# A change to a kernel

A Trainium2 kernel in Tile for eight cores. Each change is traced through the code before it is run; then its result is given, and at the end why.

## The inputs

From the reference program:

~~~python
kernel_name = 'mk_seq_postln_d1_jaxref_r8_5bcde5'
_drawn_inputs = setup_float32
def setup_float32(seed: int=0):
    np.random.seed(seed)
    _w = jnp.asarray
    def _L0_attn_setup():
        import jax, jax.numpy as jnp
        import numpy as np
        HEADS = 64
        DIM_HEAD = 64
        SCALE = DIM_HEAD ** (-0.5)
        EPS = 1e-06
        key = jax.random.key(0)
        ks = jax.random.split(key, 6)
        b, s, dim = (2, 512, 128)
        inner = HEADS * DIM_HEAD
        std = 0.02
        return {'x': jax.random.normal(ks[0], (b, s, dim), dtype=jnp.float32), 'Wq': jax.random.normal(ks[1], (dim, inner), dtype=jnp.float32) * std, 'Wk': jax.random.normal(ks[2], (dim, inner), dtype=jnp.float32) * std, 'Wv': jax.random.normal(ks[3], (dim, inner), dtype=jnp.float32) * std, 'Wo': jax.random.normal(ks[4], (inner, dim), dtype=jnp.float32) * std, 'bo': jnp.zeros((dim,), dtype=jnp.float32)}
    _L0_attn_in = _L0_attn_setup()
    def _L0_ffn_setup():
        import jax, jax.numpy as jnp
        import numpy as np
        BLOCK = 16
        _GRID = jnp.array([0.0, 0.5, 1.0, 1.5, 2.0, 3.0, 4.0, 6.0], dtype=jnp.float32)
        _MID = jnp.array([0.25, 0.75, 1.25, 1.75, 2.5, 3.5, 5.0], dtype=jnp.float32)
        def fp4_quant_dequant(x):
            shape = x.shape
            xb = x.reshape(shape[:-1] + (shape[-1] // BLOCK, BLOCK))
            scale = jnp.max(jnp.abs(xb), axis=-1, keepdims=True) / 6.0
            scale = jnp.maximum(scale, jnp.float32(1e-12))
            xn = xb / scale
            idx = jnp.searchsorted(_MID, jnp.abs(xn))
            q = _GRID[idx] * jnp.sign(xn) * scale
            return q.reshape(shape)
        def fp4_linear(x, w):
            xq = fp4_quant_dequant(x)
            wq = fp4_quant_dequant(w)
            return jnp.einsum('bsk,nk->bsn', xq, wq)
        key = jax.random.key(0)
        k1, k2, k3, k4 = jax.random.split(key, 4)
        H, I = (128, 352)
        x = jax.random.normal(k1, (4, 512, H), dtype=jnp.float32)
        w_gate = jax.random.normal(k2, (I, H), dtype=jnp.float32) * 0.02
        w_up = jax.random.normal(k3, (I, H), dtype=jnp.float32) * 0.02
        w_down = jax.random.normal(k4, (H, I), dtype=jnp.float32) * 0.02
        return {'x': x, 'w_gate': w_gate, 'w_up': w_up, 'w_down': w_down}
    _L0_ffn_in = _L0_ffn_setup()
    _d = {'L0_attn_x': _L0_attn_in['x'], 'L0_attn_Wq': _L0_attn_in['Wq'], 'L0_attn_Wk': _L0_attn_in['Wk'], 'L0_attn_Wv': _L0_attn_in['Wv'], 'L0_attn_Wo': _L0_attn_in['Wo'], 'L0_attn_bo': _L0_attn_in['bo'], 'L0_ffn_w_gate': _L0_ffn_in['w_gate'], 'L0_ffn_w_up': _L0_ffn_in['w_up'], 'L0_ffn_w_down': _L0_ffn_in['w_down']}
    _x0 = _d['L0_attn_x']
    _d['L0_attn_x'] = jax.random.normal(jax.random.fold_in(jax.random.key(0), 1), (32, 256, 128), dtype=_x0.dtype)
    del _x0
    return _d
def setup_float32(seed=0):
    import zlib
    import numpy as np
    out = dict(_drawn_inputs(seed))
    spreads = {'L0_attn_bo': (0.0, 0.1)}
    factors = {'L0_attn_Wk': 5.071, 'L0_ffn_w_gate': 5.777, 'L0_ffn_w_up': 5.683, 'L0_ffn_w_down': 5.703}
    for name, (base, spread) in spreads.items():
        noise = np.random.default_rng([zlib.crc32(name.encode()), seed]).standard_normal(out[name].shape)
        drawn = base * np.exp(spread * noise) if base else spread * noise
        out[name] = jnp.asarray(drawn.astype(out[name].dtype))
    for name, factor in factors.items():
        out[name] = (out[name] * factor).astype(out[name].dtype)
    return out
def setup_inputs():
    return {k: jnp.asarray(v).astype(jnp.bfloat16) for k, v in setup_float32(0).items()}
~~~

## The kernel

This version passes the check below.

~~~python
from contextlib import ExitStack
import concourse.bass as bass
from concourse import masks, mybir
dt = mybir.dt
ACT = mybir.ActivationFunctionType
ALU = mybir.AluOpType
AX = mybir.AxisListType
F32, BF, FH, I32 = dt.float32, dt.bfloat16, dt.float16, dt.int32
NCH = 4
H = 64
GROUPS = [7, 7, 7, 7, 6, 6, 6, 6, 6, 6]
def input_shard_spec():
    return {"L0_attn_x": (("core_a", "core_b", "hbm"), None, None)}
def kernel(tc, ins, outs):
    nc = tc.nc
    ins = {k: v[tuple([slice(None)] * len(v.shape))] for k, v in ins.items()}
    x = ins["L0_attn_x"].flatten_outer_dims()
    out = outs[0][:, :, :].flatten_outer_dims()
    with ExitStack() as st:
        cst = st.enter_context(tc.tile_pool(name="cst", bufs=1))
        big = st.enter_context(tc.tile_pool(name="big", bufs=2))
        wrk = st.enter_context(tc.tile_pool(name="wrk", bufs=2))
        ps = st.enter_context(tc.tile_pool(name="ps", bufs=1, space=bass.MemoryType.PSUM))
        xn = cst.tile([128, NCH, 2, 128], BF, name="xn")
        nc.sync.dma_start(out=xn[:], in_=x.rearrange("(c p u) d -> p c u d", p=128, u=2))
        bo_b = cst.tile([128, 128], BF, name="bo_b")
        nc.scalar.dma_start(out=bo_b[:], in_=ins["L0_attn_bo"].unsqueeze(0).to_broadcast([128, 128]))
        W = {}
        for nm in ("Wk", "Wv", "Wq"):
            W[nm] = cst.tile([128, 4096], BF, name=nm)
            for s in range(4):
                nc.sync.dma_start(out=W[nm][:, s * 1024:(s + 1) * 1024], in_=ins["L0_attn_" + nm][:, s * 1024:(s + 1) * 1024])
        Wo2 = cst.tile([128, 64, 128], BF, name="Wo2")
        wo = ins["L0_attn_Wo"].rearrange("(i j) n -> i j n", i=64)
        nc.sync.dma_start(out=Wo2[0:64], in_=wo)
        nc.sync.dma_start(out=Wo2[64:128], in_=wo)
        wraw = cst.tile([128, 1120], BF, name="wraw")
        nc.gpsimd.memset(wraw[96:128, 256:384], 0.0)
        nc.gpsimd.memset(wraw[96:128, 640:768], 0.0)
        for k, nm in enumerate(("L0_ffn_w_gate", "L0_ffn_w_up")):
            v = wraw[:, k * 384:(k + 1) * 384].rearrange("p (t d) -> p t d", d=128)
            nc.sync.dma_start(out=v[:, 0:2], in_=ins[nm][0:256, :].rearrange("(t p) d -> p t d", p=128))
            nc.sync.dma_start(out=v[0:96, 2], in_=ins[nm][256:352, :])
        nc.sync.dma_start(out=wraw[:, 768:1120], in_=ins["L0_ffn_w_down"][:, :])
        ident = cst.tile([128, 128], BF, name="ident")
        masks.make_identity(nc, ident[:])
        identh = cst.tile([128, 128], FH, name="identh")
        nc.vector.tensor_copy(out=identh[:], in_=ident[:])
        ident64 = cst.tile([128, 128], FH, name="ident64")
        nc.vector.tensor_scalar(out=ident64[:], in0=ident[:], scalar1=1.0 / 64, scalar2=None, op0=ALU.mult)
        xb = cst.tile([128, NCH, 2, 128], F32, name="xb")
        nc.gpsimd.tensor_tensor(out=xb[:], in0=xn[:], in1=bo_b[:].unsqueeze(1).unsqueeze(1).to_broadcast([128, NCH, 2, 128]), op=ALU.add)
        nhalf = cst.tile([128, 2], F32, name="nhalf")
        nc.gpsimd.memset(nhalf[:], -0.5)
        xT = cst.tile([128, NCH, 2, 128], BF, name="xT")
        def xtrans():
            for c in range(NCH):
                tp = ps.tile([128, 2, 128], BF, name="tp", tag="pj", bufs=4)
                for u in range(2):
                    nc.tensor.transpose(tp[:, u], xn[:, c, u], ident[:])
                nc.scalar.copy(out=xT[:, c], in_=tp[:])
        def quant(src, n, outt, tag, eng):
            nb = n // 16
            s3 = src.rearrange("p (b k) -> p b k", k=16)
            am = wrk.tile([128, nb], F32, name="am" + tag, bufs=1 if tag == "w" else 2)
            nc.vector.tensor_reduce(out=am[:], in_=s3, axis=AX.X, op=ALU.max, apply_absolute_value=True)
            sc = wrk.tile([128, nb], F32, name="sc" + tag, bufs=1 if tag == "w" else 2)
            nc.vector.tensor_scalar(out=sc[:], in0=am[:], scalar1=(1.0 + 2.0 ** -22) / 6.0, scalar2=1e-12, op0=ALU.mult, op1=ALU.max)
            rc = wrk.tile([128, nb], F32, name="rc" + tag, bufs=1 if tag == "w" else 2)
            nc.vector.reciprocal(out=rc[:], in_=sc[:])
            v = wrk.tile([128, n], F32, name="v" + tag, tag="qv", bufs=1)
            v3 = v[:].rearrange("p (b k) -> p b k", k=16)
            eng.tensor_tensor(out=v3, in0=s3, in1=rc[:].unsqueeze(2).to_broadcast([128, nb, 16]), op=ALU.mult)
            A = wrk.tile([128, n], F32, name="A" + tag, tag="qP", bufs=1)
            nc.scalar.activation(out=A[:], in_=v[:], func=ACT.Abs, scale=2.0 ** 22 - 4.0)
            t = wrk.tile([128, n], F32, name="t" + tag, tag="qt", bufs=1)
            nc.vector.scalar_tensor_tensor(out=t[:], in0=A[:], scalar=1.5 * 2.0 ** 22, in1=v[:], op0=ALU.max, op1=ALU.subtract)
            nc.vector.scalar_tensor_tensor(out=v[:], in0=A[:], scalar=1.5 * 2.0 ** 22, in1=t[:], op0=ALU.max, op1=ALU.subtract)
            b0 = 0
            for o in outt:
                b1 = b0 + o.shape[-1] // 16
                eng.tensor_tensor(out=o.rearrange("p (b k) -> p b k", k=16), in0=v3[:, b0:b1], in1=sc[:, b0:b1].unsqueeze(2).to_broadcast([128, b1 - b0, 16]), op=ALU.mult)
                b0 = b1
        WT = {}
        def weights():
            wq8 = cst.tile([128, 768], FH, name="wq8")
            wd8 = cst.tile([128, 352], BF, name="wd8")
            quant(wraw[:, 0:384], 384, [wq8[:, 0:384]], "w", nc.gpsimd)
            quant(wraw[:, 384:768], 384, [wq8[:, 384:768]], "w", nc.gpsimd)
            quant(wraw[:, 768:1120], 352, [wd8[:]], "w", nc.gpsimd)
            WT["g"] = cst.tile([128, 384], FH, name="WgT")
            WT["u"] = cst.tile([128, 384], FH, name="WuT")
            WT["d"] = cst.tile([128, 3, 128], BF, name="WdT")
            for k, nm in enumerate("gu"):
                tp = ps.tile([128, 384], FH, name="tpw", tag="pj", bufs=4)
                for t in range(3):
                    nc.tensor.transpose(tp[:, t * 128:(t + 1) * 128], wq8[:, k * 384 + t * 128:k * 384 + (t + 1) * 128], identh[:])
                nc.scalar.copy(out=WT[nm][:], in_=tp[:])
            tp = ps.tile([128, 3, 128], BF, name="tpw", tag="pj", bufs=4)
            for t in range(3):
                m = 128 if t < 2 else 96
                nc.tensor.transpose(tp[:m, t], wd8[:, t * 128:t * 128 + m], ident[:])
            nc.scalar.copy(out=WT["d"][:, 0:2], in_=tp[:, 0:2])
            nc.scalar.copy(out=WT["d"][:96, 2], in_=tp[:96, 2])
        def proj(c, wname, h0):
            pj = ps.tile([128, 4, 128], F32, name="pj", tag="pj", bufs=4)
            for k in range(4):
                w = W[wname][:, (h0 + k) * 64:(h0 + k + 1) * 64]
                for s in range(2):
                    nc.tensor.matmul(pj[64 * s:64 * s + 64, k], lhsT=w, rhs=xT[:, c, :, 64 * s:64 * s + 64], start=True, stop=True)
            return pj
        def ln(z, o, eng_out):
            stt = wrk.tile([128, 2, 6], F32, name="bst")
            mv = wrk.tile([128, 2, 2], F32, name="mv")
            for u in range(2):
                nc.vector.bn_stats(out=stt[:, u], in_=z[:, u])
                nc.vector.bn_aggr(out=mv[:, u], in_=stt[:, u])
            rs = wrk.tile([128, 2], F32, name="rs")
            nc.gpsimd.tensor_scalar(out=rs[:], in0=mv[:, :, 1], scalar1=1e-5, scalar2=None, op0=ALU.add)
            nc.gpsimd.tensor_tensor(out=rs[:], in0=rs[:], in1=nhalf[:], op=ALU.pow)
            for u in range(2):
                nc.vector.tensor_scalar(out=o[:, u], in0=z[:, u], scalar1=mv[:, u, 0:1], scalar2=rs[:, u:u + 1], op0=ALU.subtract, op1=ALU.mult)
        ores = [cst.tile([128, 2, 128], BF, name=f"ores{c}") for c in range(NCH)]
        ST = {}
        KD = {0: set(range(0, 16, 2)), 1: set(range(0, 16, 2)), 2: {0, 2, 4, 7, 9, 11, 13}, 3: {0, 2, 4, 7, 9, 11, 13}}
        VD = {0: set(range(0, 16, 2)), 1: {3, 8, 13}, 2: {5, 10}, 3: {2, 6, 10, 13, 15}}
        QD = {0: set(), 1: set(), 2: set(), 3: set()}
        ATT = [(0, 7), (7, 7), (14, 7), (21, 7), (28, 6), (34, 6), (40, 6), (46, 6), (52, 6), (58, 6)]
        def kunit(c, g):
            if g == 0:
                ST["acc", c] = wrk.tile([128, 4, 128], F32, name="acc", bufs=1)
                ST["accb", c] = wrk.tile([128, 10, 4, 128], FH, name="accb", bufs=1)
            acc, accb = ST["acc", c], ST["accb", c]
            kd = sorted(KD[c])
            pj = proj(c, "Wk", g * 4)
            if g in KD[c]:
                if g == kd[0]:
                    nc.vector.tensor_scalar(out=acc[:], in0=pj[:], scalar1=0.0, scalar2=None, op0=ALU.max)
                else:
                    nc.vector.scalar_tensor_tensor(out=acc[:] if g != kd[-1] else accb[:, 16 - len(kd)], in0=pj[:], scalar=0.0, in1=acc[:], op0=ALU.max, op1=ALU.add)
            else:
                nc.scalar.activation(out=accb[:, g - sum(k < g for k in kd)], in_=pj[:], func=ACT.Relu)
        def ksum(c):
            accb = ST["accb", c]
            kp = ps.tile([128, 128], F32, name="kp", tag="pj", bufs=4)
            n = (17 - len(KD[c])) * 4
            for k in range(n):
                nc.tensor.matmul(kp[:], lhsT=ident64[:], rhs=accb[:, k // 4, k % 4], start=k == 0, stop=k == n - 1)
            ST["ks", c] = wrk.tile([128, 1, 128], FH, name="ks")
            nc.scalar.copy(out=ST["ks", c][:, 0], in_=kp[:])
        def vunit(c, g):
            ks = ST["ks", c]
            if g == 0:
                ST["V", c] = big.tile([128, 65, 128], FH, name="V")
                nc.scalar.copy(out=ST["V", c][:, 64:65], in_=ks[:])
            V = ST["V", c]
            pj = proj(c, "Wv", g * 4)
            vs = V[:, g * 4:(g + 1) * 4]
            if g in VD[c]:
                nc.vector.tensor_tensor(out=vs, in0=pj[:], in1=ks[:].to_broadcast([128, 4, 128]), op=ALU.mult)
            else:
                nc.scalar.copy(out=vs, in_=pj[:])
                nc.gpsimd.tensor_tensor(out=vs, in0=vs, in1=ks[:].to_broadcast([128, 4, 128]), op=ALU.mult)
        def qunit(c, g):
            if g == 0:
                ST["Q", c] = big.tile([128, 128, 64], FH, name="Q")
            pj = proj(c, "Wq", g * 4)
            if g in QD[c]:
                nc.vector.tensor_scalar(out=ST["Q", c][:, :, g * 4:(g + 1) * 4].rearrange("p t h -> p h t"), in0=pj[:], scalar1=0.0, scalar2=None, op0=ALU.max)
            else:
                nc.scalar.activation(out=ST["Q", c][:, :, g * 4:(g + 1) * 4].rearrange("p t h -> p h t"), in_=pj[:], func=ACT.Relu)
        def att(c, gi):
            s0, n = ATT[gi]
            Q, V = ST["Q", c], ST["V", c]
            if gi == 0:
                ST["O", c] = big.tile([128, 64, 2, 64], FH, name="O", bufs=2)
            O = ST["O", c]
            at = ps.tile([128, 2, 512], F32, name="at", tag="at", bufs=2)
            a4 = at[:, :, 0:455].rearrange("p r (n j) -> p r n j", j=65)
            for s in range(n):
                for r in range(2):
                    for u in range(2):
                        tk = u * 64 + s0 + s
                        nc.tensor.matmul(a4[64 * u:64 * u + 64, r, s], lhsT=Q[64 * r:64 * r + 64, tk], rhs=V[64 * r:64 * r + 64, :, tk], start=True, stop=True)
            rc = wrk.tile([128, 2, 7], F32, name="nrm", bufs=4)
            nc.vector.tensor_scalar(out=rc[:, :, :n], in0=a4[:, :, :n, 64], scalar1=8e-6 / 64, scalar2=None, op0=ALU.add)
            nc.vector.reciprocal(out=rc[:, :, :n], in_=rc[:, :, :n])
            nc.vector.tensor_tensor(
                out=O[:].rearrange("p j r s -> p r s j")[:, :, s0:s0 + n, :],
                in0=a4[:, :, :n, 0:64],
                in1=rc[:, :, :n].unsqueeze(3).to_broadcast([128, 2, n, 64]),
                op=ALU.mult)
        def wo(c, b):
            if b == 0:
                ST["y", c] = ps.tile([128, 2, 512], F32, name="y", tag="at", bufs=2)
            y, O = ST["y", c], ST["O", c]
            for j in range(b * 8, b * 8 + 8):
                for r in range(2):
                    for u in range(2):
                        nc.tensor.matmul(y[64 * r:64 * r + 64, u, 0:128], lhsT=O[64 * u:64 * u + 64, j, r], rhs=Wo2[64 * u:64 * u + 64, j], start=j == 0, stop=j == 63)
        def ffn(c):
            y = ST["y", c]
            z = wrk.tile([128, 2, 128], F32, name="z")
            nc.vector.tensor_tensor(out=z[:], in0=y[:, :, 0:128], in1=xb[:, c], op=ALU.add)
            x1 = wrk.tile([128, 2, 128], F32, name="x1")
            ln(z, x1, nc.vector)
            xq = wrk.tile([128, 256], FH, name="xq")
            quant(x1[:].rearrange("p u d -> p (u d)"), 256, [xq[:]], "x", nc.gpsimd)
            yield
            tp = ps.tile([128, 2, 128], FH, name="tpx", tag="pj", bufs=4)
            for u in range(2):
                nc.tensor.transpose(tp[:, u], xq[:, u * 128:(u + 1) * 128], identh[:])
            xqT = wrk.tile([128, 2, 128], FH, name="xqT")
            nc.scalar.copy(out=xqT[:], in_=tp[:])
            yield
            h = wrk.tile([128, 2, 352], F32, name="h", bufs=1)
            for u in range(2):
                gu = ps.tile([128, 2, 512], F32, name="gu", tag="at", bufs=2)
                nc.tensor.matmul(gu[:, 0, 0:352], lhsT=xqT[:, u], rhs=WT["g"][:, 0:352], start=True, stop=True)
                nc.tensor.matmul(gu[:, 1, 0:352], lhsT=xqT[:, u], rhs=WT["u"][:, 0:352], start=True, stop=True)
                sg = wrk.tile([128, 352], F32, name="sg", bufs=1)
                nc.scalar.activation(out=sg[:], in_=gu[:, 0, 0:352], func=ACT.Silu)
                nc.vector.tensor_tensor(out=h[:, u], in0=gu[:, 1, 0:352], in1=sg[:], op=ALU.mult)
            hq = wrk.tile([128, 2, 352], BF, name="hq", bufs=1)
            quant(h[:].rearrange("p u d -> p (u d)"), 704, [hq[:].rearrange("p u d -> p (u d)")], "h", nc.gpsimd)
            yield
            tp = ps.tile([128, 3, 2, 128], BF, name="tph", tag="pj", bufs=4)
            hqT = wrk.tile([128, 3, 2, 128], BF, name="hqT", bufs=1)
            for u in range(2):
                for t in range(3):
                    m = 128 if t < 2 else 96
                    nc.tensor.transpose(tp[:m, t, u], hq[:, u, t * 128:t * 128 + m], ident[:])
            nc.scalar.copy(out=hqT[:, 0:2], in_=tp[:, 0:2])
            nc.scalar.copy(out=hqT[:96, 2], in_=tp[:96, 2])
            yield
            dn = ps.tile([128, 2, 128], F32, name="dn", tag="pj", bufs=4)
            for u in range(2):
                for t in range(3):
                    m = 128 if t < 2 else 96
                    nc.tensor.matmul(dn[:, u], lhsT=hqT[:m, t, u], rhs=WT["d"][:m, t], start=t == 0, stop=t == 2)
            z2 = wrk.tile([128, 2, 128], F32, name="z2", tag="z")
            nc.vector.tensor_tensor(out=z2[:], in0=dn[:], in1=x1[:], op=ALU.add)
            ln(z2, ores[c], nc.vector)
        def merge(*streams):
            ev = []
            for k, (a, b, steps) in enumerate(streams):
                for i, f in enumerate(steps):
                    ev.append((a + i * (b - a) // len(steps), k, i, f))
            for e in sorted(ev, key=lambda e: e[:3]):
                e[3]()
        def K(c):
            return [lambda g=g: kunit(c, g) for g in range(16)]
        def V(c):
            return [lambda g=g: vunit(c, g) for g in range(16)]
        def Q(c):
            return [lambda g=g: qunit(c, g) for g in range(16)]
        def A(c):
            return [lambda g=g: att(c, g) for g in range(10)]
        def Wo(c):
            return [lambda b=b: wo(c, b) for b in range(8)]
        FF = [ffn(c) for c in range(NCH)]
        def F(c, t):
            return (t, t + 1, [lambda: next(FF[c], None)])
        with tc.manual_schedule(engines={mybir.EngineType.PE}):
            xtrans()
            for f in K(0):
                f()
            ksum(0)
            merge((0, 4, K(1)), (1, 6, V(0)), (4, 9, Q(0)), (6, 7, [lambda: ksum(1)]))
            merge((0, 5, A(0)), (0, 4, K(2)), (0, 4, V(1)), (1, 5, Q(1)), (4, 5, [lambda: ksum(2)]), (4, 5, [weights]))
            merge((0, 4, Wo(0)), F(0, 4), (4, 9, A(1)), F(0, 8), F(0, 8), (6, 7, [lambda: ksum(3)]), (0, 4, K(3)), (0, 7, V(2)), (2, 9, Q(2)))
            merge((0, 4, Wo(1)), F(0, 3), F(0, 4), F(1, 4), (4, 9, A(2)), F(1, 8), F(1, 8), (0, 7, V(3)), (1, 9, Q(3)))
            merge((0, 5, A(3)), (0, 4, Wo(2)), F(1, 2), F(1, 3), F(2, 4), F(2, 5), F(2, 5))
            for f in Wo(3):
                f()
            merge(F(3, 0), F(2, 1), F(2, 2), F(3, 3), F(3, 3), F(3, 4), F(3, 5))
            for g in FF:
                next(g, None)
        every = [cst.tile([128, 8, 256], BF, name=f"every{c}") for c in range(NCH)]
        with tc.collective(replica_groups=[list(range(8))], shared_outs=[e[:] for e in every], sems=NCH) as cc:
            for c in range(NCH):
                cc.remote_dma_broadcast_einops(every[c][:], ores[c][:].rearrange("p u d -> p (u d)"), remote_sem=cc.sems[c], repeat="R p f -> S p R f")
            for c in range(NCH):
                cc.wait_inc(cc.sems[c], 16, acquire=[every[c][:]])
        ov = out.rearrange("(r c p u) d -> c p r (u d)", r=8, c=NCH, p=128)
        for c in range(NCH):
            (nc.sync if c % 2 else nc.scalar).dma_start(out=ov[c], in_=every[c][:])
~~~

## The check

Each version is built for the chip and then run in the instruction-level simulator with its race detector on. The run must end, and the outputs must be finite and agree with the reference within bounds. A version can fail by a data race, a semaphore race, a deadlock, NaN or inf, wrong values, a read of memory that it has not written, or a refusal by the build. The simulator fills memory that was never written with NaN and refuses most reads of bytes that still belong to an earlier tile. Tile gives a tile its slot at its first write; tiles of one tag take their slots in the order in which the code first writes them, while other ready work may be reordered; a deadlock over slots is found when the kernel is built.

## Change 1, to the kernel above

~~~diff
--- before.py
+++ after.py
@@ -73,6 +73,7 @@
             eng.tensor_tensor(out=v3, in0=s3, in1=rc[:].unsqueeze(2).to_broadcast([128, nb, 16]), op=ALU.mult)
             A = wrk.tile([128, n], F32, name="A" + tag, tag="qP", bufs=1)
             nc.scalar.activation(out=A[:], in_=v[:], func=ACT.Abs, scale=2.0 ** 22 - 4.0)
+            yield
             t = wrk.tile([128, n], F32, name="t" + tag, tag="qt", bufs=1)
             nc.vector.scalar_tensor_tensor(out=t[:], in0=A[:], scalar=1.5 * 2.0 ** 22, in1=v[:], op0=ALU.max, op1=ALU.subtract)
             nc.vector.scalar_tensor_tensor(out=v[:], in0=A[:], scalar=1.5 * 2.0 ** 22, in1=t[:], op0=ALU.max, op1=ALU.subtract)
@@ -85,9 +86,12 @@
         def weights():
             wq8 = cst.tile([128, 768], FH, name="wq8")
             wd8 = cst.tile([128, 352], BF, name="wd8")
-            quant(wraw[:, 0:384], 384, [wq8[:, 0:384]], "w", nc.gpsimd)
-            quant(wraw[:, 384:768], 384, [wq8[:, 384:768]], "w", nc.gpsimd)
-            quant(wraw[:, 768:1120], 352, [wd8[:]], "w", nc.gpsimd)
+            for i, (k0, k1, o) in enumerate(((0, 384, wq8[:, 0:384]), (384, 768, wq8[:, 384:768]), (768, 1120, wd8[:]))):
+                q = quant(wraw[:, k0:k1], k1 - k0, [o], "w", nc.gpsimd)
+                next(q)
+                yield
+                next(q, None)
+                yield
             WT["g"] = cst.tile([128, 384], FH, name="WgT")
             WT["u"] = cst.tile([128, 384], FH, name="WuT")
             WT["d"] = cst.tile([128, 3, 128], BF, name="WdT")
@@ -102,6 +106,7 @@
                 nc.tensor.transpose(tp[:m, t], wd8[:, t * 128:t * 128 + m], ident[:])
             nc.scalar.copy(out=WT["d"][:, 0:2], in_=tp[:, 0:2])
             nc.scalar.copy(out=WT["d"][:96, 2], in_=tp[:96, 2])
+            yield
         def proj(c, wname, h0):
             pj = ps.tile([128, 4, 128], F32, name="pj", tag="pj", bufs=4)
             for k in range(4):
@@ -109,15 +114,18 @@
                 for s in range(2):
                     nc.tensor.matmul(pj[64 * s:64 * s + 64, k], lhsT=w, rhs=xT[:, c, :, 64 * s:64 * s + 64], start=True, stop=True)
             return pj
-        def ln(z, o, eng_out):
+        def lnstat(z):
             stt = wrk.tile([128, 2, 6], F32, name="bst")
             mv = wrk.tile([128, 2, 2], F32, name="mv")
             for u in range(2):
                 nc.vector.bn_stats(out=stt[:, u], in_=z[:, u])
+            for u in range(2):
                 nc.vector.bn_aggr(out=mv[:, u], in_=stt[:, u])
             rs = wrk.tile([128, 2], F32, name="rs")
             nc.gpsimd.tensor_scalar(out=rs[:], in0=mv[:, :, 1], scalar1=1e-5, scalar2=None, op0=ALU.add)
             nc.gpsimd.tensor_tensor(out=rs[:], in0=rs[:], in1=nhalf[:], op=ALU.pow)
+            return mv, rs
+        def lnapply(z, mv, rs, o):
             for u in range(2):
                 nc.vector.tensor_scalar(out=o[:, u], in0=z[:, u], scalar1=mv[:, u, 0:1], scalar2=rs[:, u:u + 1], op0=ALU.subtract, op1=ALU.mult)
         ores = [cst.tile([128, 2, 128], BF, name=f"ores{c}") for c in range(NCH)]
@@ -140,14 +148,19 @@
                     nc.vector.scalar_tensor_tensor(out=acc[:] if g != kd[-1] else accb[:, 16 - len(kd)], in0=pj[:], scalar=0.0, in1=acc[:], op0=ALU.max, op1=ALU.add)
             else:
                 nc.scalar.activation(out=accb[:, g - sum(k < g for k in kd)], in_=pj[:], func=ACT.Relu)
-        def ksum(c):
+        def ksum(c, a, b):
             accb = ST["accb", c]
-            kp = ps.tile([128, 128], F32, name="kp", tag="pj", bufs=4)
             n = (17 - len(KD[c])) * 4
-            for k in range(n):
-                nc.tensor.matmul(kp[:], lhsT=ident64[:], rhs=accb[:, k // 4, k % 4], start=k == 0, stop=k == n - 1)
-            ST["ks", c] = wrk.tile([128, 1, 128], FH, name="ks")
-            nc.scalar.copy(out=ST["ks", c][:, 0], in_=kp[:])
+            a, b = a * n // 4, b * n // 4
+            if a == 0:
+                ST["kp", c] = ps.tile([128, 128], F32, name="kp", tag="pj", bufs=4)
+            kp = ST["kp", c]
+            for k in range(a, b):
+                for s in (0, 64):
+                    nc.tensor.matmul(kp[s:s + 64], lhsT=ident64[s:s + 64, s:s + 64], rhs=accb[s:s + 64, k // 4, k % 4], start=k == 0, stop=k == n - 1)
+            if b == n:
+                ST["ks", c] = wrk.tile([128, 1, 128], FH, name="ks")
+                nc.scalar.copy(out=ST["ks", c][:, 0], in_=kp[:])
         def vunit(c, g):
             ks = ST["ks", c]
             if g == 0:
@@ -169,43 +182,61 @@
                 nc.vector.tensor_scalar(out=ST["Q", c][:, :, g * 4:(g + 1) * 4].rearrange("p t h -> p h t"), in0=pj[:], scalar1=0.0, scalar2=None, op0=ALU.max)
             else:
                 nc.scalar.activation(out=ST["Q", c][:, :, g * 4:(g + 1) * 4].rearrange("p t h -> p h t"), in_=pj[:], func=ACT.Relu)
-        def att(c, gi):
-            s0, n = ATT[gi]
+        def att(c, *gs):
             Q, V = ST["Q", c], ST["V", c]
-            if gi == 0:
+            if gs[0][0] == 0:
                 ST["O", c] = big.tile([128, 64, 2, 64], FH, name="O", bufs=2)
             O = ST["O", c]
-            at = ps.tile([128, 2, 512], F32, name="at", tag="at", bufs=2)
-            a4 = at[:, :, 0:455].rearrange("p r (n j) -> p r n j", j=65)
-            for s in range(n):
-                for r in range(2):
-                    for u in range(2):
-                        tk = u * 64 + s0 + s
-                        nc.tensor.matmul(a4[64 * u:64 * u + 64, r, s], lhsT=Q[64 * r:64 * r + 64, tk], rhs=V[64 * r:64 * r + 64, :, tk], start=True, stop=True)
-            rc = wrk.tile([128, 2, 7], F32, name="nrm", bufs=4)
-            nc.vector.tensor_scalar(out=rc[:, :, :n], in0=a4[:, :, :n, 64], scalar1=8e-6 / 64, scalar2=None, op0=ALU.add)
-            nc.vector.reciprocal(out=rc[:, :, :n], in_=rc[:, :, :n])
-            nc.vector.tensor_tensor(
-                out=O[:].rearrange("p j r s -> p r s j")[:, :, s0:s0 + n, :],
-                in0=a4[:, :, :n, 0:64],
-                in1=rc[:, :, :n].unsqueeze(3).to_broadcast([128, 2, n, 64]),
-                op=ALU.mult)
+            Ov = O[:].rearrange("p j r s -> p r s j")
+            W4 = []
+            for gi, mode in gs:
+                s0, n = ATT[gi]
+                at = ps.tile([128, 2, 512], F32, name="at", tag="at", bufs=2)
+                a4 = at[:, :, 0:455].rearrange("p r (n j) -> p r n j", j=65)
+                for s in range(n):
+                    for r in range(2):
+                        for u in range(2):
+                            tk = u * 64 + s0 + s
+                            nc.tensor.matmul(a4[64 * u:64 * u + 64, r, s], lhsT=Q[64 * r:64 * r + 64, tk], rhs=V[64 * r:64 * r + 64, :, tk], start=True, stop=True)
+                W4.append((a4, wrk.tile([128, 2, 7], F32, name="nrm", bufs=4), s0, n, mode))
+            for a4, rc, s0, n, mode in W4:
+                nc.vector.tensor_scalar(out=rc[:, :, :n], in0=a4[:, :, :n, 64], scalar1=8e-6 / 64, scalar2=None, op0=ALU.add)
+            for a4, rc, s0, n, mode in W4:
+                nc.vector.reciprocal(out=rc[:, :, :n], in_=rc[:, :, :n])
+            for a4, rc, s0, n, mode in W4:
+                rb = rc[:, :, :n].unsqueeze(3).to_broadcast([128, 2, n, 64])
+                if mode == "D":
+                    nc.vector.tensor_tensor(out=Ov[:, :, s0:s0 + n, :], in0=a4[:, :, :n, 0:64], in1=rb, op=ALU.mult)
+                else:
+                    tmp = ST["tmp"][:, mode]
+                    nc.scalar.copy(out=tmp[:, :, :n], in_=a4[:, :, :n, 0:64])
+                    nc.gpsimd.tensor_tensor(out=Ov[:, :, s0:s0 + n, :], in0=tmp[:, :, :n], in1=rb, op=ALU.mult)
         def wo(c, b):
             if b == 0:
-                ST["y", c] = ps.tile([128, 2, 512], F32, name="y", tag="at", bufs=2)
+                if c < 2:
+                    y = ps.tile([128, 2, 512], F32, name="y", tag="at", bufs=2)
+                    ST["y", c] = [y[:, 0, 0:128], y[:, 1, 0:128]]
+                else:
+                    ST["y", c] = [ps.tile([128, 128], F32, name="yu", tag="pj", bufs=4)[:] for u in range(2)]
             y, O = ST["y", c], ST["O", c]
             for j in range(b * 8, b * 8 + 8):
                 for r in range(2):
                     for u in range(2):
-                        nc.tensor.matmul(y[64 * r:64 * r + 64, u, 0:128], lhsT=O[64 * u:64 * u + 64, j, r], rhs=Wo2[64 * u:64 * u + 64, j], start=j == 0, stop=j == 63)
+                        nc.tensor.matmul(y[u][64 * r:64 * r + 64], lhsT=O[64 * u:64 * u + 64, j, r], rhs=Wo2[64 * u:64 * u + 64, j], start=j == 0, stop=j == 63)
         def ffn(c):
             y = ST["y", c]
             z = wrk.tile([128, 2, 128], F32, name="z")
-            nc.vector.tensor_tensor(out=z[:], in0=y[:, :, 0:128], in1=xb[:, c], op=ALU.add)
+            for u in range(2):
+                nc.vector.tensor_tensor(out=z[:, u], in0=y[u], in1=xb[:, c, u], op=ALU.add)
             x1 = wrk.tile([128, 2, 128], F32, name="x1")
-            ln(z, x1, nc.vector)
+            mv, rs = lnstat(z)
+            yield
+            lnapply(z, mv, rs, x1)
             xq = wrk.tile([128, 256], FH, name="xq")
-            quant(x1[:].rearrange("p u d -> p (u d)"), 256, [xq[:]], "x", nc.gpsimd)
+            q = quant(x1[:].rearrange("p u d -> p (u d)"), 256, [xq[:]], "x", nc.gpsimd)
+            next(q)
+            yield
+            next(q, None)
             yield
             tp = ps.tile([128, 2, 128], FH, name="tpx", tag="pj", bufs=4)
             for u in range(2):
@@ -215,14 +246,19 @@
             yield
             h = wrk.tile([128, 2, 352], F32, name="h", bufs=1)
             for u in range(2):
-                gu = ps.tile([128, 2, 512], F32, name="gu", tag="at", bufs=2)
-                nc.tensor.matmul(gu[:, 0, 0:352], lhsT=xqT[:, u], rhs=WT["g"][:, 0:352], start=True, stop=True)
-                nc.tensor.matmul(gu[:, 1, 0:352], lhsT=xqT[:, u], rhs=WT["u"][:, 0:352], start=True, stop=True)
+                ga = ps.tile([128, 352], F32, name="ga", tag="pj", bufs=4)
+                up = ps.tile([128, 352], F32, name="up", tag="pj", bufs=4)
+                nc.tensor.matmul(ga[:], lhsT=xqT[:, u], rhs=WT["g"][:, 0:352], start=True, stop=True)
+                nc.tensor.matmul(up[:], lhsT=xqT[:, u], rhs=WT["u"][:, 0:352], start=True, stop=True)
                 sg = wrk.tile([128, 352], F32, name="sg", bufs=1)
-                nc.scalar.activation(out=sg[:], in_=gu[:, 0, 0:352], func=ACT.Silu)
-                nc.vector.tensor_tensor(out=h[:, u], in0=gu[:, 1, 0:352], in1=sg[:], op=ALU.mult)
+                nc.scalar.activation(out=sg[:], in_=ga[:], func=ACT.Silu)
+                nc.vector.tensor_tensor(out=h[:, u], in0=up[:], in1=sg[:], op=ALU.mult)
+                yield
             hq = wrk.tile([128, 2, 352], BF, name="hq", bufs=1)
-            quant(h[:].rearrange("p u d -> p (u d)"), 704, [hq[:].rearrange("p u d -> p (u d)")], "h", nc.gpsimd)
+            q = quant(h[:].rearrange("p u d -> p (u d)"), 704, [hq[:].rearrange("p u d -> p (u d)")], "h", nc.gpsimd)
+            next(q)
+            yield
+            next(q, None)
             yield
             tp = ps.tile([128, 3, 2, 128], BF, name="tph", tag="pj", bufs=4)
             hqT = wrk.tile([128, 3, 2, 128], BF, name="hqT", bufs=1)
@@ -240,7 +276,9 @@
                     nc.tensor.matmul(dn[:, u], lhsT=hqT[:m, t, u], rhs=WT["d"][:m, t], start=t == 0, stop=t == 2)
             z2 = wrk.tile([128, 2, 128], F32, name="z2", tag="z")
             nc.vector.tensor_tensor(out=z2[:], in0=dn[:], in1=x1[:], op=ALU.add)
-            ln(z2, ores[c], nc.vector)
+            mv, rs = lnstat(z2)
+            yield
+            lnapply(z2, mv, rs, ores[c])
         def merge(*streams):
             ev = []
             for k, (a, b, steps) in enumerate(streams):
@@ -254,28 +292,40 @@
             return [lambda g=g: vunit(c, g) for g in range(16)]
         def Q(c):
             return [lambda g=g: qunit(c, g) for g in range(16)]
-        def A(c):
-            return [lambda g=g: att(c, g) for g in range(10)]
+        def A(c, *seq):
+            it = iter(range(10))
+            return [(t, t + 1, [lambda gs=[(next(it), m) for m in ms]: att(c, *gs)]) for t, ms in seq]
+        def KS(c, *ts):
+            n = len(ts)
+            return [(t, t + 1, [lambda i=i: ksum(c, i * 4 // n, (i + 1) * 4 // n)]) for i, t in enumerate(ts)]
         def Wo(c):
             return [lambda b=b: wo(c, b) for b in range(8)]
-        FF = [ffn(c) for c in range(NCH)]
-        def F(c, t):
-            return (t, t + 1, [lambda: next(FF[c], None)])
-        with tc.manual_schedule(engines={mybir.EngineType.PE}):
+        FF = {}
+        def fstep(c):
+            if c not in FF:
+                FF[c] = ffn(c)
+            next(FF[c], None)
+        def F(c, *ts):
+            return [(t, t + 1, [lambda: fstep(c)]) for t in ts]
+        WG = weights()
+        def WQ(*ts):
+            return [(t, t + 1, [lambda: next(WG, None)]) for t in ts]
+        E = mybir.EngineType
+        with tc.manual_schedule(engines={E.PE, E.Activation, E.DVE, E.Pool}):
             xtrans()
             for f in K(0):
                 f()
-            ksum(0)
-            merge((0, 4, K(1)), (1, 6, V(0)), (4, 9, Q(0)), (6, 7, [lambda: ksum(1)]))
-            merge((0, 5, A(0)), (0, 4, K(2)), (0, 4, V(1)), (1, 5, Q(1)), (4, 5, [lambda: ksum(2)]), (4, 5, [weights]))
-            merge((0, 4, Wo(0)), F(0, 4), (4, 9, A(1)), F(0, 8), F(0, 8), (6, 7, [lambda: ksum(3)]), (0, 4, K(3)), (0, 7, V(2)), (2, 9, Q(2)))
-            merge((0, 4, Wo(1)), F(0, 3), F(0, 4), F(1, 4), (4, 9, A(2)), F(1, 8), F(1, 8), (0, 7, V(3)), (1, 9, Q(3)))
-            merge((0, 5, A(3)), (0, 4, Wo(2)), F(1, 2), F(1, 3), F(2, 4), F(2, 5), F(2, 5))
+            ksum(0, 0, 4)
+            merge(*KS(1, 5, 6, 7), (0, 4, K(1)), (0, 6, V(0)), (3, 9, Q(0)))
+            merge(*KS(2, 5, 6, 7), *A(0, (0, "DD"), (1, "DD"), (2, "D"), (3, "DD"), (4, "D"), (5, "DD")), *WQ(1, 2, 3, 4, 5, 6, 7), (0, 5, K(2)), (0, 7, V(1)), (1, 8, Q(1)))
+            merge(*KS(3, 5, 6, 7), (0, 4, Wo(0)), *F(0, 4, 5, 6, 7), *A(1, (1, "D"), (2, "D"), (4, "DD"), (5, "DD"), (6, "DD"), (7, "DD")), (0, 4, K(3)), (0, 6, V(2)), (1, 8, Q(2)))
+            merge((0, 4, Wo(1)), *F(0, 0, 0, 1, 2, 3, 4, 5), *F(1, 4, 5, 6, 7), *A(2, (1, "D"), (2, "D"), (4, "DD"), (5, "DD"), (6, "DD"), (7, "DD")), (0, 6, V(3)), (0, 8, Q(3)))
+            ST["tmp"] = wrk.tile([128, 10, 4, 128], FH, name="accb", bufs=1)[:].rearrange("p a b c -> p (a b c)").bitcast(F32)[:, 0:1792].rearrange("p (m r n j) -> p m r n j", m=2, r=2, n=7)
+            merge((0, 4, Wo(2)), *F(1, 0, 0, 1, 2, 3, 4, 5), *A(3, (0, "DD"), (1, [0, "D"]), (2, ["D", 1]), (3, "DD"), (4, [0, "D"])), *F(2, 4, 5, 6, 7, 8, 8, 9, 9))
             for f in Wo(3):
                 f()
-            merge(F(3, 0), F(2, 1), F(2, 2), F(3, 3), F(3, 3), F(3, 4), F(3, 5))
-            for g in FF:
-                next(g, None)
+            for c in (3, 2, 3, 2, 3, 2, 3, 3, 3, 3, 3, 3, 3, 3, 3, 3):
+                fstep(c)
         every = [cst.tile([128, 8, 256], BF, name=f"every{c}") for c in range(NCH)]
         with tc.collective(replica_groups=[list(range(8))], shared_outs=[e[:] for e in every], sems=NCH) as cc:
             for c in range(NCH):
~~~

### Trace

1. The hunks in order.
- `quant` gains a `yield` after the Abs activation; tags "qv", "qP", "qt" (bufs=1) now stay held across it.
- `weights` becomes a generator of seven steps.
- `ln` splits into `lnstat` and `lnapply`; tags "z", "mv", "rs" are held between them.
- `ksum(c, a, b)` runs in parts; `kp` (tag "pj") stays live, and each matmul is split into two 64-row, 64-column ones.
- `att` takes several groups, with up to two "at" tiles live; mode 0 or 1 goes through ACT and GpSimd.
- `wo`: for c >= 2, `y` becomes two "pj" tiles.
- `ffn` has more yields; `gu` becomes `ga` and `up` on "pj".
- The schedule is rewritten, four engines are placed in `manual_schedule`, and `ST["tmp"]` reuses tag "accb".

2. Steps of `ffn`: s1 z and stats; s2 apply and first quant half; s3 second half; s4 `tpx`; s5 and s6 the two u; s7 first half of "h"; s8 second half; s9 `tph`; s10 `dn`, z2, stats; s11 apply. That makes 11. Chunk 0 gets 4 + 7, chunk 1 gets 4 + 7, and chunk 2 gets 8 + 3. Chunk 3 appears 13 times in the closing tuple, and the surplus ends on `next(FF[c], None)`. All chunks finish, so every `ores` is written. `WQ(1..7)` gives weights its six halves plus the transposes.

3. With four engines in code order, could a tile need a slot whose holder is released only by later code? Every data dependence points backward in the code, so the test is the number of tiles live at each code point.

4. "qv", "qP" and "qt" have one slot. Does another quant start between two halves? In the second merge only weights quantizes, its halves strictly alternating. In the third only chunk 0 does, s2 at 5 and s3 at 6. In the fourth, chunk 0 has s7 at 1 and s8 at 2, while chunk 1 has s2 at 5 and s3 at 6. In the fifth, chunk 1 has s7 at 1 and s8 at 2; chunk 2 has s2 at 5, s3 at 6, then s7 and s8 at 9, with chunk 2 alone there. In the tail, chunk 3's s2 and s3 enclose only chunk 2's s10, which has no quant. No overlap.

5. "at" has two slots, and "DD" takes both. `y` for c = 0 lives from time 0 to chunk 0's s1 at 4. Groups at 1 and 2 are single "D", giving y plus one. At time 4 the stream order is F before A (`*F(0, 4, 5, 6, 7), *A(1, ...`), so the reads `in0=y[u]` precede the first "DD". The fourth merge lists `*F(1, 4, 5, 6, 7)` before `*A(2`, with the same result. In the fifth merge `y` is in "pj". The maximum is two.

6. "pj" has four slots. In merges 1 to 3 `kp` is live from 5 to 7 beside one transient tile. The fifth merge is tight: Wo(2) at time 0 writes both `yu`, then s5 of chunk 1 takes `ga` and `up`: 2 + 2 = 4. The Silu reads `ga` and the DVE multiply reads `up` inside s5, so s6 has two free slots. `tph` at 3 and `dn` at 4 make three. Chunk 2's s1 at 4 frees the `yu` pair. After Wo(3), its two tiles are read first, by `fstep(3)`. The count never reaches five.

7. Two-slot working tags. In the fourth merge at time 4 chunk 0's z2 and chunk 1's z are live together: two. s11 and s2 at time 5 release them. "mv" and "rs" match that, and the fifth merge repeats it. In the tail chunk 3's s2 frees z before chunk 2's s10. x1 lives from s2 to s10: in the tail chunks 2 and 3 hold two. "nrm" has four slots and at most two per call. `h`, `sg`, `hq` and `hqT` have one slot, and no two chunks are within s5 to s10 at once: chunk 2 ends s10 before chunk 3 starts s5. No cycle over slots.

8. `big`: V(2) and Q(2) come in the third merge after A(0) ended in the second; V(3) and Q(3) in the fourth after A(1). O(2) follows Wo(0), and O(3) follows Wo(1). `ks` 2 reuses the slot of `ks` 0 after V(0), and `ks` 3 that of `ks` 1 after V(1), whose last time is 15*7//16 = 6 of the second merge.

9. `ksum` parts: `KS` with three times gives (0,1), (1,2), (2,4). For n = 36 these are 0–9, 9–18, 18–36; for n = 40, 0–10, 10–20, 20–40. `a == 0` and `b == n` each hold once. K(2) under (0, 5) ends at 15*5//16 = 4, before 5; K(1) and K(3) end at 3. All `accb` slices precede the first matmul: for len(kd)=8, indices 0–7 and 8; for 7, 0–8 and 9.

10. The identity is block diagonal, so `ident64[s:s + 64, s:s + 64]` gives the same product for each half. Do the two `start` flags destroy each other? The Trainium skill's PSUM page gives a zero region of one bank by the quadrants written. The halves write quadrants 0–1 and 2–3, so each clears its own only, and the banks of interleaved tiles differ.

11. Could the halves collide as different row tiles in one bank? The PSUM page carries AWS's warning that different row tiles cannot access one bank at the same time, and its measurement reports the error for one bank and quadrant. Here the quadrants are disjoint, and within one half the row tile is constant. The measured condition is not met, but the AWS sentence is wider and speaks of the bank. `att` and `wo` keep each row tile in its own bank (`a4[..., r, s]`, `y[u]`); `ksum` does not. This remains a residual risk, not an established fault.

12. `A`: the counts are 2+2+1+2+1+2, 1+1+2·4 twice, and 2·5, each 10. `next(it)` runs when the lambda default is built, so indices are in order and the first call of each chunk has `gs[0][0] == 0`.

13. `ST["tmp"]`: 5120 fp16 become 2560 fp32; 1792 = 2·2·7·64, within bounds. The old accb's last reader is ksum(3), in the third merge. ACT writes `tmp[:, :, :n]` and GpSimd reads the same slice. GpSimd reads only SBUF (`tmp`, `rb`) and writes O, so the rule against PSUM operands there holds. The rewrite of mode 0 at times 2 and 4 waits on the Pool read through tracked tile access.

14. ACT's copy and DVE's denominator read touch the same "at" banks. Tile orders same-bank accesses of two engines within a tensor, so no read-read collision remains.

15. `ffn` shapes: `y[u]` is [128,128] in both forms and matches `xb[:, c, u]`. `ga` and `up` use 1408 bytes, one bank each. PSUM stays at 4 + 4 banks. `WT` is written by time 7 of the second merge and first read in the fourth. SBUF gains no tag of note.

16. Splitting `lnstat` changes no arithmetic: `bn_aggr` still reads the `stt[:, u]` written before it, and `rs` is read after Pool writes it.

17. Weighing: the slot counts close with no excess, the tightest being "pj" at four in the fifth merge, freed by the Silu and the multiply inside s5. The riskiest new access is `kp[s:s + 64]`, two row tiles in one bank, closed by disjoint quadrants under the measured rule. No certain fault was found, so a pass is forecast, with a bank conflict and an overlooked slot cycle as the remaining doubts.

Verdict before the run: it passes the check (chance of passing: 75 in 100).

### Result

The version passed the check.

## Why change 1 passed

A near version deadlocked:

~~~text
concourse.bass_interp.DeadlockException: Deadlock detected!
Tile at_2636 (needed by I-2637, InstMatmult from kernel.py::200) is waiting for a slot of tag 'at' (without tag= or offset=, a tile's tag is its name) of pool 'ps' (bufs=2); all of that tag's slots are held by at_2606, y_1928.
If the tiles on a line above must be live at the same time, raise bufs= for their tag or give some of them another tag.
Core 0, ins I-2638, InstMatmult from kernel.py::200 deadlocked waiting for instruction I-2637, InstMatmult from kernel.py::200 to start in instruction I-2638
[cut]
~~~

From that version to this one:

~~~diff
--- before.py
+++ after.py
@@ -319,13 +319,12 @@
             merge(*KS(1, 5, 6, 7), (0, 4, K(1)), (0, 6, V(0)), (3, 9, Q(0)))
             merge(*KS(2, 5, 6, 7), *A(0, (0, "DD"), (1, "DD"), (2, "D"), (3, "DD"), (4, "D"), (5, "DD")), *WQ(1, 2, 3, 4, 5, 6, 7), (0, 5, K(2)), (0, 7, V(1)), (1, 8, Q(1)))
-            merge(*KS(3, 5, 6, 7), (0, 4, Wo(0)), *A(1, (1, "D"), (2, "D"), (4, "DD"), (5, "DD"), (6, "DD"), (7, "DD")), *F(0, 4, 5, 6, 7), (0, 4, K(3)), (0, 6, V(2)), (1, 8, Q(2)))
-            merge((0, 4, Wo(1)), *F(0, 0, 0, 1, 2, 3, 4, 5), *A(2, (1, "D"), (2, "D"), (4, "DD"), (5, "DD"), (6, "DD"), (7, "DD")), *F(1, 4, 5, 6, 7), (0, 6, V(3)), (0, 8, Q(3)))
+            merge(*KS(3, 5, 6, 7), (0, 4, Wo(0)), *F(0, 4, 5, 6, 7), *A(1, (1, "D"), (2, "D"), (4, "DD"), (5, "DD"), (6, "DD"), (7, "DD")), (0, 4, K(3)), (0, 6, V(2)), (1, 8, Q(2)))
+            merge((0, 4, Wo(1)), *F(0, 0, 0, 1, 2, 3, 4, 5), *F(1, 4, 5, 6, 7), *A(2, (1, "D"), (2, "D"), (4, "DD"), (5, "DD"), (6, "DD"), (7, "DD")), (0, 6, V(3)), (0, 8, Q(3)))
             ST["tmp"] = wrk.tile([128, 10, 4, 128], FH, name="accb", bufs=1)[:].rearrange("p a b c -> p (a b c)").bitcast(F32)[:, 0:1792].rearrange("p (m r n j) -> p m r n j", m=2, r=2, n=7)
-            merge((0, 4, Wo(2)), *F(1, 0, 0, 1, 2, 3, 4, 5), *A(3, (0, "DD"), (1, [0, "D"]), (2, ["D", 1]), (3, "DD"), (4, [0, "D"])), *F(2, 4, 5, 6, 7, 8))
+            merge((0, 4, Wo(2)), *F(1, 0, 0, 1, 2, 3, 4, 5), *A(3, (0, "DD"), (1, [0, "D"]), (2, ["D", 1]), (3, "DD"), (4, [0, "D"])), *F(2, 4, 5, 6, 7, 8, 8, 9, 9))
             for f in Wo(3):
                 f()
-            for t in range(16):
-                fstep(3)
-                fstep(2)
+            for c in (3, 2, 3, 2, 3, 2, 3, 3, 3, 3, 3, 3, 3, 3, 3, 3):
+                fstep(c)
         every = [cst.tile([128, 8, 256], BF, name=f"every{c}") for c in range(NCH)]
         with tc.collective(replica_groups=[list(range(8))], shared_outs=[e[:] for e in every], sems=NCH) as cc:
~~~

The change lets one `att` call hold two "at" tiles, and that tag has `bufs=2`. `y` for chunks 0 and 1 still lives on "at", from `Wo` at time 0 until s1 of `ffn`, `in0=y[u]`, at time 4. The first "DD" of `A(1` and of `A(2` is also at time 4. `merge` sorts by `e[:3]`, so at equal times the earlier stream is emitted first. Here `*F(0, 4, 5, 6, 7)` stands before `*A(1` and `*F(1, 4, 5, 6, 7)` before `*A(2`, so `y` is read before the pair is allocated.

The near version lists `A` first. Its message says at_2636 waits for a slot held by at_2606 and y_1928. Inside `att`, DVE reads both denominators before either multiply. The first tile is therefore not released until the second is filled, and on in-order DVE the read of `y` stands behind both. These are chunk 0's `y` and the first "DD" of `A(1`: PE keeps code order and blocks there before it reaches the fourth merge, although the message itself does not name the chunk. The slot count comes from the code and the message.

The near version's tail would, by the code, also start chunk 2's s7 between chunk 3's s2 and s3, with one "qv" slot; that was not run. The passing version finishes s7 and s8 at time 9.

On a chip. No chip run of this version is shown, and a pass in the simulator leaves that open.

The trace in hindsight. Step 5 decided it: it placed `F` before `A` at time 4 and counted two "at" tiles at most, exactly what the near version broke. Step 4's check of "qv" covers the tail that the same diff reordered.

Step 13 is false in "The rewrite of mode 0 at times 2 and 4": mode 0 is written at times 1 and 4, so it is rewritten only at 4, and time 2 writes mode 1. The order is unaffected. Step 1 is false in naming "qt" among the tags held across the new `yield`: `t` is created and first written after it and last read in the same half, so of the three tags named there only "qv" and "qP" are held across it. The check in step 4 still holds.

The result settles the slot doubt of step 17 for this build. It does not settle step 11's doubt over two row tiles of `kp` in one bank, since the Trainium skill's measurement covers one bank and quadrant while AWS's sentence speaks of the whole bank.

To carry over. When a step starts to hold both slots of a two-slot tag under a manual engine order, find each older tile of that tag and check that its last read is emitted before the pair; at equal `merge` times the stream order decides.
